# A change to a kernel

A Trainium2 kernel in raw Bass. Each change is traced through the code before it is run; then its result is given, and at the end why.

## The inputs

From the reference program:

~~~python
kernel_name = 'mk_hybrid_d1_jaxref_r8_591ad9'
~~~

The reference program's inputs, by name, type and shape:

~~~text
L0_attn_a_hidden_states: float32 [8, 512, 128]
L0_attn_a_ln_weight: float32 [128]
L0_attn_a_ln_bias: float32 [128]
L0_attn_a_k_weight: float32 [512, 128]
L0_attn_a_q_weight: float32 [512, 128]
L0_attn_a_bias: float32 [128]
L0_attn_b_w_qkv: float32 [384, 128]
L0_attn_b_w_out: float32 [128, 128]
L0_ffn_gate_w: float32 [128, 8]
L0_ffn_gate_b: float32 [8]
L0_ffn_w1: float32 [8, 128, 512]
L0_ffn_b1: float32 [8, 512]
L0_ffn_w2: float32 [8, 512, 128]
L0_ffn_b2: float32 [8, 128]
L0_ffn_ws1: float32 [128, 512]
L0_ffn_bs1: float32 [512]
L0_ffn_ws2: float32 [512, 128]
L0_ffn_bs2: float32 [128]
~~~

## The kernel

This version passes the check below. Parts that the changes do not touch are left out, as marked.

~~~python
from contextlib import ExitStack
import numpy as np
import concourse.bass as bass
from concourse import mybir
ALU = mybir.AluOpType
ACT = mybir.ActivationFunctionType
F32 = mybir.dt.float32
F16 = mybir.dt.float16
BF16 = mybir.dt.bfloat16
U32 = mybir.dt.uint32
I32 = mybir.dt.int32
AX = mybir.AxisListType
RMAX = bass.bass_isa.ReduceOp.max
P = 128
LN_EPS = 1e-5
HEADS, HEAD_DIM = 16, 8
E = 8
TPG = 4
GT = TPG * P
HB = 4
# ... lines 21 to 26 left out
GUARD = float((1e-12 * np.pi ** 9) ** 2)
CHUNKS = 8
# ... lines 29 to 34 stand in the diff
    engine.wait_ge(semaphore, value)
def settle(engine, passed):
    engine.sem_inc(passed, 1)
def steps(engine, count, unroll, parts, table=None):
    most = max(lag for lag, _ in parts)
    first = unroll * (1 + -(-max(0, most - 1) // unroll)) if unroll > 2 else 2 * -(-(most + 1) // 2)
    loops = max(0, (count - first) // unroll)
    def straight(s):
        for lag, part in parts:
            u = s - lag
            if 0 <= u < count:
                part(u, u // unroll, u % unroll, *(table(u, 1) if table else ()))
    if loops < 2:
        for s in range(count + most):
            straight(s)
        return
    for s in range(first):
        straight(s)
    with engine.Fori(0, loops) as i:
        known = {}
        for k in range(unroll):
            for lag, part in parts:
                c = (k - lag) % unroll
                h = i + (first + k - lag - c) // unroll
                if table and k - lag not in known:
                    known[k - lag] = table(i * unroll + (first + k - lag), 1)[0]
                part(h * unroll + c, h, c, *([known[k - lag]] if table else ()))
    for s in range(first + loops * unroll, count + most):
        straight(s)
def build(nc, x_in, ln_w, ln_b, k_w, q_w, a_bias, w_qkv, w_out, gate_w, gate_b,
          w1, b1, w2, b2, ws1, bs1, ws2, bs2, out):
    B, S, D = x_in.shape
    NG = B * S // GT
    NT = NG * TPG
    TOK = NT * P
    assert D == P and S == GT
# ... lines 71 to 74 left out
    HT = NT // 2
    PADS = E + SPARE
# ... lines 77 to 82 stand in the diff
    with ctx:
        def sb(name, shape, dt=F32):
            return ctx.enter_context(nc.sbuf_tensor(name, shape, dt))
        def sem(name):
            return ctx.enter_context(nc.semaphore(name))
        X = sb("X", [P, NT, D])
        big = sb("big", [P, NA * 1024])
# ... lines 90 to 92 left out
        def carve(shape):
            n = int(np.prod(shape))
            ap = big[:, carved[0]:carved[0] + n]
            carved[0] += n
            names = "abcd"[:len(shape)]
            sizes = dict(zip(names, shape))
            return ap.rearrange(f"p ({' '.join(names)}) -> p {' '.join(names)}", **sizes)
        QT = sb("QT", [P, TOK])
        XT = QT[:].bitcast(F16).rearrange("p (g c t) -> p g c t", g=NG, c=2)
        W1H, W1L = sb("W1H", [P, WE], F16), sb("W1L", [P, WE], F16)
        W2H, W2L = sb("W2H", [P, WE], F16), sb("W2L", [P, WE], F16)
        KW, KT, QW = sb("KW", [P, HB, D]), sb("KT", [P, HB * P]), sb("QW", [P, HB, D])
        WQKV, WQKVT = sb("WQKV", [P, 3, D]), sb("WQKVT", [P, 3 * D])
        WO, WOT = sb("WO", [P, D]), sb("WOT", [P, D])
# ... lines 107 to 117 stand in the diff
        chain_on = sb("chain_on", [P, E, NT // 2])
        unit_no = sb("unit_no", [P, UNITS])
        iota_i = sb("iota_i", [P, UNITS], I32)
        dest = sb("dest", [P, NT, 2], I32)
# ... lines 122 to 125 left out
        INV1, INV2, INVG, SB = (scl[:, i:i + 1] for i in range(4, 8))
# ... lines 127 to 131 left out
        PB = sb("PB", [P, 2, HB, GT])
        quarters = PB[:].rearrange("p r b t -> p (r b t)")
        XN = quarters[:, 0:2 * GT].rearrange("p (r t d) -> p r t d", r=2, t=TPG)
# ... lines 135 to 140 left out
        XR = quarters.bitcast(F16).rearrange("p (t n) -> p t n", t=NT)
        XHL = carve([4 * TPG * ROW]).bitcast(F16).rearrange("p (r t c n) -> p r t c n", r=4, t=TPG, c=2)
        HF = SC
        pad_rows = carve([PADS * RS_TILES * ROW // 2]).bitcast(F16).rearrange("p (e r n) -> p e r n",
                                                                              e=PADS, r=RS_TILES)
        parts_at = carved[0]
        XNG = carve([2, TPG, D])
        carved[0] = parts_at
# ... lines 149 to 155 stand in the diff
        DD, TH = sb("DD", [P, NT]), sb("TH", [P, NT])
        IXF, SLF = sb("IXF", [P, NT, 2]), sb("SLF", [P, NT, 2])
        PM = sb("PM", [P, NT, E], BF16)
        D1 = sb("D1", [P, E, HT])
# ... lines 160 to 169 left out
        SLT = CB2
# ... lines 171 to 182 left out
        QF, KF = carve([2, GT]), carve([2, TPG, D])
        QP, KP = carve([2, GT]), carve([2, TPG, D])
        QM, KM = YSQ, RN
        VF = carve([2, TPG, D + 1])
# ... lines 187 to 189 left out
        OT = carve([2, GT])
        assert carved[0] <= NA * 1024, carved[0]
        PA = [ctx.enter_context(nc.psum_tensor(f"PA{i}", [P, 1024], F32)) for i in range(2)]
        PBk = [ctx.enter_context(nc.psum_tensor(f"PB{i}", [P, 512], F32)) for i in range(2)]
        PC = [ctx.enter_context(nc.psum_tensor(f"PC{i}", [P, 512], F32)) for i in range(2)]
# ... lines 195 to 201 left out
        b_read = [sem(f"b_read{i}") for i in range(2)]
# ... lines 203 to 208 left out
        for layer in range(2):
# ... lines 210 to 228 left out
        def read(ring, part, slot, n):
            return used(ring, part, slot) + n + 1
        names = """x_first x_second kw_loaded small_loaded w1_loaded w2_loaded consts_made
            scales_made peak_made amax_made amax_reduced gate_split bias_scaled w_hi w_split
            k_squares k_prepared k_rs k_normed setup_t wot_copied pool_passed act_passed dve_passed
            bn_done stat_step var_ready root_ready xn_done
            yt_a ysq_a norm_a qt_a bias_added
            s_ready u_ready r_ready
# ... lines 237 to 243 stand in the diff
            tail_loaded0 tail_loaded1 tail_loaded2 tail_loaded3 tail_loaded4 tail_loaded5
            rh_ready gelu_done rhh_ready rhl_ready ro_ready dst_ready out_done
            result_stored0 result_stored1 result_stored2 result_stored3 result_stored4 result_stored5
            yg_loaded0 yg_loaded1 yg_loaded2 yg_loaded3 x_moe1 x_moe
            l_xt l_q_ready l_kv_ready l_qe l_ke l_qf l_kf l_vf
# ... lines 249 to 255 stand in the diff
        tail_loaded = [s[f"tail_loaded{i}"] for i in range(RING)]
        yg_loaded = [s[f"yg_loaded{i}"] for i in range(4)]
# ... lines 258 to 261 left out
        def z_slot(n):
            at = (n + NA - CHUNKS + 1) % NA
# ... lines 264 to 276 left out
        block = ctx.enter_context(nc.Block())
        @block.sync
        def _(sp):
            grouped = X[:].rearrange("p (g t) d -> p g t d", t=TPG)
            for half, name in enumerate(("x_first", "x_second")):
                mine = slice(half * NG // 2, (half + 1) * NG // 2)
                sp.dma_start(grouped[:, mine, :, :], x_view[:, mine, :, :]).then_inc(s[name], 16)
            sp.dma_start(KW[:], k_w.rearrange("(b p) d -> p b d", p=P)).then_inc(s["kw_loaded"], 16)
            small = [(LNW[:], ln_w.unsqueeze(1)), (LNB[:], ln_b.unsqueeze(1)),
                     (ABIAS[:], a_bias.partition_broadcast(P)), (GB[:], gate_b.partition_broadcast(P)),
                     (GWT[:], gate_w), (QW[:], q_w.rearrange("(b p) d -> p b d", p=P)),
# ... lines 288 to 297 stand in the diff
            sp.dma_start(w2_stage[:, 0:E * HB * P].rearrange("p (e h d) -> p e h d", e=E, h=HB),
# ... lines 299 to 304 stand in the diff
                for e in range(E):
                    row = sp.value_load(PADI[0:1, e:e + 1], min_val=0, max_val=E * REGION - RU)
                    sp.dma_start(routed[bass.ds(row, RU), :].rearrange("(r p) n -> p r n", p=P),
                                 pad_rows[:, e, :, :].bitcast(I32)).then_inc(s["pads_stored"], 16)
                if layer == 0:
                    for t in range(SPARE):
                        r0 = E * REGION + t * RU
                        sp.dma_start(routed[r0:r0 + RU, :].rearrange("(r p) n -> p r n", p=P),
                                     pad_rows[:, E + t, :, :].bitcast(I32)).then_inc(s["pads_stored"], 16)
                sp.wait_ge(s["pads_stored"], 16 * (E * (layer + 1) + SPARE))
                for k in range(4):
                    sp.wait_ge(scattered[k], 16 * 2 * TPG * (NG // 4) * (layer + 1))
                def load_rows(u, h, k):
                    wait(sp, s["rh_ready"], layer * UNITS + u - RING + 1)
                    wait(sp, s["dst_ready"], layer * UNITS + u - RING + 1)
# ... lines 320 to 322 left out
                    sp.dma_start_transpose(XT2[:, k, :, :], unit[:, 0:2 * P]).then_inc(xt_turned[k], 16)
# ... lines 324 to 327 left out
                for k in range(RING):
                    sp.wait_ge(result_stored[k], 16 * RS_TILES * turns(layer + 1, k))
                def load_results(g, h, k):
                    wait(sp, s["x_moe"], layer * NG + g - 3)
                    sp.dma_start(YG[:, bass.ds(k, 1), :],
                                 results_view[:, bass.ds(g, 1), :]).then_inc(yg_loaded[k], 16)
# ... lines 334 to 341 left out
        def _(pool):
            made = [0]
            def const(ins):
                made[0] += 1
                ins.then_inc(s["consts_made"], 1)
                pool.wait_ge(s["consts_made"], made[0])
# ... lines 348 to 351 left out
            const(pool.affine_select(out=ident[:], in_=ident[:], compare_op=ALU.not_equal, fill=1.0,
                                     base=0, pattern=[[-1, P]], channel_multiplier=1))
# ... lines 354 to 356 left out
            const(pool.affine_select(out=before[:], in_=onesb[:], compare_op=ALU.is_gt, fill=0.0,
                                     base=0, pattern=[[1, P]], channel_multiplier=-1))
            heads = mask[:, 0:D].rearrange("p (h e) -> p h e", h=HEADS)
            const(pool.memset(mask[:], 1.0))
            for view, inner in ((heads, [[0, HEAD_DIM]]), (mask[:, D:D + HEADS], [])):
                const(pool.affine_select(out=view, in_=view, compare_op=ALU.is_ge, fill=0.0, base=0,
                                         pattern=[[-HEAD_DIM, HEADS]] + inner, channel_multiplier=1))
                const(pool.affine_select(out=view, in_=view, compare_op=ALU.is_ge, fill=0.0,
                                         base=HEAD_DIM - 1, pattern=[[HEAD_DIM, HEADS]] + inner,
                                         channel_multiplier=-1))
            const(pool.iota(iota_i[:, 0:E], pattern=[[1, E]], base=0, channel_multiplier=0))
            const(pool.tensor_copy(iota_e[:, 0, :], iota_i[:, 0:E]))
            const(pool.tensor_scalar(region_of[:], iota_e[:, 0, :], float(REGION), None, ALU.mult))
            const(pool.memset(chain_on[:], 1.0))
            const(pool.memset(chain_on[:, :, 0:1], 0.0))
            const(pool.iota(iota_i[:], pattern=[[1, UNITS]], base=0, channel_multiplier=0))
            const(pool.tensor_copy(unit_no[:], iota_i[:]))
# ... lines 374 to 379 stand in the diff
            pool.wait_ge(s["k_squares"], HB)
            pool.tensor_scalar(kss[:], kss[:], 1e-24, None, ALU.max).then_inc(s["k_prepared"], 1)
# ... lines 382 to 385 left out
            def add_bias(g, h, k):
                pool.wait_ge(s["xn_done"], TPG * (g + 1))
                pool.tensor_tensor(out=X[:, bass.ds(g * TPG, TPG), :], in0=X[:, bass.ds(g * TPG, TPG), :],
                                   in1=ABIAS[:].unsqueeze(1).to_broadcast([P, TPG, D]),
                                   op=ALU.add).then_inc(s["bias_added"], 1)
            pool.wait_ge(s["scales_made"], SCALE_STEPS)
            for c in range(CHUNKS):
# ... lines 393 to 399 stand in the diff
                    return
# ... lines 401 to 409 left out
            pool.wait_ge(s["at_ready"], NA)
            pool.memset(pad_rows[:], 0.0).then_inc(s["pads_made"], 1)
            pool.wait_ge(s["pads_made"], 1)
            pool.iota(pad_rows[:, :, :, AT_DEST:AT_GATE].bitcast(I32),
                      pattern=[[RU, PADS], [P, RS_TILES], [0, 1]], base=2 * TOK,
                      channel_multiplier=1).then_inc(s["pads_made"], 1)
# ... lines 416 to 438 left out
        def _(act):
# ... lines 440 to 443 left out
            for b in range(HB):
                act.activation(junk[:, b, :], KW[:, b, :], ACT.Square,
# ... lines 446 to 452 stand in the diff
                act.activation(QT[:, bass.ds(g * GT, GT)], PBk[k][:], ACT.Identity, scale=LNW[:],
                               bias=LNB[:]).then_inc(b_read[k], 1)
# ... lines 455 to 459 left out
            act.wait_ge(s["consts_made"], CONSTS)
# ... lines 461 to 509 left out
            for layer in range(2):
# ... lines 511 to 540 left out
                def turn(g, h, k, half):
                    n = layer * NG + g
                    act.wait_ge(s["xt_ready"], n + 1)
                    act.activation(XT[:, bass.ds(g, 1), :, :].rearrange("p a c t -> p (a c t)"),
                                   PBk[k][:].bitcast(F16), ACT.Copy).then_inc(b_read[k], 1)
                def shared_gelu(n, h, k, early=False):
# ... lines 547 to 551 left out
                    for b in range(2):
                        col = E * HB + 2 * (k % 2) + b
                        ins = act.activation(HF[:, k, b * GT:(b + 1) * GT], PA[k % 2][:, b * GT:(b + 1) * GT],
                                             ACT.Gelu, scale=INV1, bias=B1T[:, col:col + 1])
                    ins.then_inc(a_read[k % 2], 1)
                root(roots(1 + 2 * layer))
                wait(act, s["hl_ready"], layer * NA)
                wait(act, s["rhl_ready"], layer * UNITS)
                wait(act, s["h1_ready"], layer * NA)
# ... lines 561 to 564 left out
                for half in range(2):
                    steps(act, NG // 2, 2, of_half(half, (0, hi_part), (1, turn)))
                    act.wait_ge(s["gap_ready"], 2 * layer + half + 1)
                    tiles = slice(half * HT, (half + 1) * HT)
# ... lines 569 to 581 stand in the diff
                    g, slot = 2 * h + k // 2, k // 2
# ... lines 583 to 591 stand in the diff
                    wait(act, s["rhl_ready"], m - 2)
                    settle(act, s["act_passed"])
                    for b in range(HB):
                        ins = act.activation(HF[:, k % 3, b * RU:(b + 1) * RU], up_out(k, b),
                                             ACT.Gelu, scale=INV1, bias=B1T[:, bass.ds(b1_at + b, 1)])
                    ins.then_inc(s["gelu_done"], 1)
                act.wait_ge(s["table_ready"], layer + 1)
                act.wait_ge(s["hl_ready"], (layer + 1) * NA)
                steps(act, UNITS, RING, [(0, routed_gelu)],
                      table_values(mybir.EngineType.Activation, UB, HB))
        @block.tensor
        def _(pe):
            pe.wait_ge(s["consts_made"], CONSTS)
            pe.wait_ge(s["k_normed"], HB)
# ... lines 606 to 612 stand in the diff
            nb = (E + 1) * HB
            pe.transpose(PC[0][:, 0:nb], B1R[:], ident[0:nb, 0:nb]).then_inc(s["setup_t"], 1)
            def query_turn(g, h, k):
                pe.wait_ge(s["xn_done"], TPG * (g + 1))
                wait(pe, b_read[k], used("B", "query", k) + h)
                for t in range(TPG):
                    last = pe.transpose(PBk[k][:, t * P:(t + 1) * P], XN[:, k, t, :], ident[:])
                last.then_inc(s["yt_a"], 1)
# ... lines 621 to 624 left out
            def score(n, h, k):
# ... lines 626 to 628 left out
                for b in range(2):
                    blk = 2 * (k % 2) + b
                    last = pe.matmul(PA[k % 2][:, b * GT:(b + 1) * GT], KT[:, blk * P:(blk + 1) * P],
                                     QT[:, bass.ds(g * GT, GT)])
                last.then_inc(s["s_ready"], 1)
            pe.wait_ge(b_read[0], 1)
# ... lines 635 to 640 left out
            def value(n, h, k):
# ... lines 642 to 646 left out
                for t in range(TPG):
                    for b in range(HB):
                        last = pe.matmul(PC[slot][:, t * D:(t + 1) * D], PB[:, slot, b, t * P:(t + 1) * P],
# ... lines 650 to 652 left out
            for layer in range(2):
                if layer:
                    part = "linear"
                    def lin_kv(g, h, k):
                        pe.wait_ge(b_read[k], read("B", part, k, 2 * h))
                        wait(pe, a_read[k], used("A", part, k) + 3 * h)
                        for t in range(TPG):
                            last = pe.matmul(PA[k][:, t * 2 * D:(t + 1) * 2 * D],
# ... lines 661 to 665 left out
                    def lin_state(g, h, k):
# ... lines 667 to 669 left out
                        for t in range(TPG):
                            last = pe.matmul(PBk[k][:, 0:D + 1], KF[:, k, t, :], VF[:, k, t, :],
                                             start=(t == 0), stop=(t == TPG - 1))
                        last.then_inc(s["l_state"], 1)
                    def lin_out(g, h, k):
# ... lines 675 to 677 left out
                        for t in range(TPG):
                            last = pe.matmul(PA[k][:, t * 256:t * 256 + D + HEADS],
                                             QF[:, k, t * P:(t + 1) * P], KVM[:, k, :])
                        last.then_inc(s["l_out"], 1)
                    def lin_turn_out(g, h, k):
                        pe.wait_ge(a_read[k], read("A", part, k, 3 * h + 1))
                        for t in range(TPG):
                            last = pe.transpose(PA[k][:, t * P:(t + 1) * P], OB2[:, k, t, :], ident[:])
                        last.then_inc(s["l_ot"], 1)
                    def lin_turn_x(g, h, k):
                        pe.wait_ge(s["xn_done"], 2 * NT + TPG * (g + 1))
                        wait(pe, b_read[k], used("B", part, k) + 2 * h)
                        for t in range(TPG):
                            last = pe.transpose(PBk[k][:, t * P:(t + 1) * P], XN[:, k, t, :], ident[:])
                        last.then_inc(s["l_xt"], 1)
                    def lin_project(g, h, k):
                        pe.wait_ge(a_read[k], read("A", part, k, 3 * h + 2))
                        wait(pe, c_read[k], used("C", part, k) + 2 * h + 1)
                        for t in range(TPG):
                            last = pe.matmul(PC[k][:, t * D:(t + 1) * D], OT[:, k, t * P:(t + 1) * P], WOT[:])
# ... lines 698 to 701 left out
                def turn(g, h, k, half):
# ... lines 703 to 706 left out
                    for c in range(2):
                        for t in range(TPG):
                            o = c * GT + t * P
                            last = pe.transpose(t16[:, o:o + P],
# ... lines 711 to 713 left out
                def gate(g, h, k, half):
# ... lines 715 to 717 left out
                    for t in range(TPG):
                        for i, (c, w) in enumerate(((0, 0), (0, 1), (1, 0), (1, 1))):
                            x = XT[:, bass.ds(g, 1), c, t * P:(t + 1) * P].rearrange("p a t -> p (a t)")
                            last = pe.matmul(PC[k][:, t * E:(t + 1) * E], x, GS[:, w, :],
                                             start=(i == 0), stop=(i == 3))
                    last.then_inc(s["gate_ready"], 1)
                sp_ = f"shared{layer}"
                def shared_up(n, h, k, early=False):
# ... lines 726 to 729 left out
                    for b in range(2):
# ... lines 731 to 735 left out
                        last = pe.matmul(o, W1L[:, c:c + P], xh, start=False, stop=True)
                    last.then_inc(s["h1_ready"], 1)
# ... lines 738 to 740 left out
                pe.wait_ge(s["bias_scaled"], 1)
                for half in range(2):
                    steps(pe, NG // 2, 2, of_half(half, (1, turn), (2, gate)))
                    for n in range(half * EARLY // 2, (half + 1) * EARLY // 2):
                        shared_up(n, 0, n, early=True)
                    pe.wait_ge(s["pm_ready"], 2 * layer + half + 1)
                    pm = PM[:, half * HT:(half + 1) * HT, :].rearrange("p t e -> p (t e)")
                    for ring, weights, done in ((0, onesb, "counts_ready"), (1, before, "places_ready")):
                        wait(pe, c_read[ring], used("C", f"route{layer}{'ab'[half]}", ring))
                        pe.matmul(PC[ring][:, 0:HT * E], weights[:], pm).then_inc(s[done], 1)
                def gate_turn(n, h, k):
# ... lines 752 to 761 stand in the diff
                        return
                    slot, m = k // 2, layer * NA + n
                    pe.wait_ge(s["hl_ready"], m + 1)
                    wait(pe, c_read[slot], used("C", sp_, slot) + h)
                    pe.wait_ge(b_read[slot], read("B", sp_, slot, h))
                    for t in range(TPG):
                        o = PC[slot][:, t * D:(t + 1) * D]
                        for b in range(HB):
                            c = (E * HB + b) * P
                            hh, hl = HH[:, slot, b, t * P:(t + 1) * P], HL[:, slot, b, t * P:(t + 1) * P]
# ... lines 772 to 780 stand in the diff
                    wait(pe, s["gelu_done"], m - 2)
                    xh, xl = XT2[:, k, 0, :], XT2[:, k, 1, :]
                    for b in range(HB):
                        o = up_out(k, b)
                        at = bass.ds(pe.snap(w_at + b * P), P)
                        pe.matmul(o, W1H[:, at], xh, start=True, stop=False)
                        pe.matmul(o, W1H[:, at], xl, start=False, stop=False)
                        last = pe.matmul(o, W1L[:, at], xh, start=False, stop=True)
                    last.then_inc(s["rh_ready"], 1)
                def routed_down(u, h, k, w_at):
# ... lines 791 to 794 left out
                    for r in range(RS_TILES):
                        o = down_out(k)[:, r * D:(r + 1) * D]
                        for b in range(HB):
                            rows = slice(b * RU + r * P, b * RU + (r + 1) * P)
                            hh, hl = HH3[:, k % 3, rows], HL3[:, k % 3, rows]
                            at = blocks[b]
                            pe.matmul(o, hh, W2H[:, at], start=(b == 0), stop=False)
                            pe.matmul(o, hl, W2H[:, at], start=False, stop=False)
                            last = pe.matmul(o, hh, W2L[:, at], start=False, stop=(b == HB - 1))
                    last.then_inc(s["ro_ready"], 1)
# ... lines 805 to 808 left out
        def _(dve):
# ... lines 810 to 820 left out
                def step(ins):
                    stat_steps[0] += 1
                    ins.then_inc(s["stat_step"], 1)
                    dve.wait_ge(s["stat_step"], stat_steps[0])
# ... lines 825 to 876 left out
            dve.wait_ge(s["consts_made"], CONSTS)
            def setup_copies():
                dve.wait_ge(s["setup_t"], 1)
                dve.tensor_copy(KT[:], PBk[0][:]).then_inc(b_read[0], 1)
                dve.wait_ge(s["setup_t"], 2)
                dve.tensor_copy(WOT[:], PBk[1][:, 3 * P:4 * P]).then_inc(s["wot_copied"], 1)
                dve.tensor_copy(WQKVT[:], PBk[1][:, 0:3 * P]).then_inc(b_read[1], 1)
# ... lines 884 to 890 stand in the diff
                dve.tensor_reduce(amax[:, 3:4], B1T[:], AX.X, ALU.max,
                                  apply_absolute_value=True).then_inc(s["amax_made"], 1)
            statistics(0, setup_copies, small_peaks)
            def largest_weights(n):
                stage = (w1_stage, w2_stage)[n // 2]
                for i in range(PIECES):
                    at = n % 2 * PIECES + i
                    dve.tensor_reduce(peaks[:, n // 2, at:at + 1], stage[:, at * PIECE:(at + 1) * PIECE], AX.X,
                                      ALU.max, apply_absolute_value=True).then_inc(s["peak_made"], 1)
            PIECES, PIECE = NG // 2, WE // NG
            def scales():
                dve.wait_ge(s["amax_reduced"], 1)
                made = [0]
                def scale(ins):
                    made[0] += 1
                    ins.then_inc(s["scales_made"], 1)
# ... lines 907 to 909 left out
                scale(dve.scalar_tensor_tensor(bound, scl[:, 8:9], 1.02 * D, amaxr[:, 3:4], ALU.mult, ALU.add))
# ... lines 911 to 915 left out
                scale(dve.tensor_scalar(INVG, scl[:, 10:11], 2.0 ** -14 / X_SCALE, None, ALU.mult))
# ... lines 917 to 923 stand in the diff
                                         ALU.subtract).then_inc(s["gate_split"], 1)
            def weight_rest(c):
                lo, hi, stage, scale_ = ((W1L, W1H, w1_stage, S1), (W2L, W2H, w2_stage, S2))[c // (CHUNKS // 2)]
                part_ = weight_part(c)
                dve.wait_ge(s["w_hi"], c + 1)
                dve.scalar_tensor_tensor(lo[:, part_], stage[:, part_], scale_, hi[:, part_], ALU.mult,
                                         ALU.subtract).then_inc(s["w_split"], 1)
# ... lines 931 to 937 left out
            for n in range(NA + 4):
# ... lines 939 to 952 left out
                if n >= 4:
# ... lines 954 to 959 stand in the diff
                                         ALU.mult).then_inc(s["p3_ready"], 1)
# ... lines 961 to 966 left out
            def add_values(n, h, k):
# ... lines 968 to 972 left out
                for t in range(TPG):
                    row = X[:, bass.ds(g * TPG + t, 1), :].rearrange("p a d -> p (a d)")
                    last = dve.scalar_tensor_tensor(row, PC[slot][:, t * D:(t + 1) * D],
                                                    RX[:, slot, t:t + 1], row, ALU.mult, ALU.add)
                last.then_inc(c_read[slot], 1)
# ... lines 978 to 982 left out
            for layer in range(2):
                sp_ = f"shared{layer}"
                if layer:
                    part = "linear"
# ... lines 987 to 1048 left out
                def routing(half):
                    letter = "ab"[half]
                    rt, n = f"route{layer}{letter}", [(2 * layer + half) * ROUTE_STEPS]
                    first, done = half * HT, 2 * layer + half + 1
                    mine = slice(first, first + HT)
                    def step(*several):
                        for ins in several:
                            n[0] += 1
                            ins.then_inc(s["route_step"], 1)
                        dve.wait_ge(s["route_step"], n[0])
# ... lines 1059 to 1082 left out
                    dve.tensor_tensor(PADF[:], EX[:, :, HT - 1], tiles[:, :, HT - 1],
                                      ALU.add).then_inc(c_read[0], 1)
                    dve.wait_ge(s["places_ready"], done)
                    dve.tensor_tensor(PLACE, PC[1][:, 0:HT * E].rearrange("p (t e) -> p t e", t=HT),
                                      EX.rearrange("p e t -> p t e"), ALU.add).then_inc(c_read[1], 1)
# ... lines 1088 to 1091 left out
                    for c in range(2):
                        ins = dve.tensor_reduce(SLF[:, mine, c], SLT[:, c, :, :], AX.X, ALU.add)
                        if c == 0:
                            step(ins)
                    ins.then_inc(s["routed_out_ready"], 1)
                    assert n[0] == done * ROUTE_STEPS, n[0]
                    dve.wait_ge(s["routed_out_ready"], done)
                def rows(g):
# ... lines 1100 to 1102 left out
                    dve.tensor_copy(XHL[:, slot, :, :, 0:2 * P], XR[:, xg(g), :].unsqueeze(2).to_broadcast(
                        [P, TPG, 2, 2 * P])).then_inc(s["rows_ready"], 1)
                    dve.tensor_copy(XHL[:, slot, :, :, AT_DEST:AT_GATE].bitcast(I32),
                                    dest[:, xg(g), :].unsqueeze(3)).then_inc(s["rows_ready"], 1)
# ... lines 1107 to 1112 stand in the diff
                    g = 2 * h + k // 2
                    wait(dve, s["y_ready"], layer * NG + g - 1)
                    b = slice(2 * (k % 2), 2 * (k % 2) + 2)
# ... lines 1116 to 1118 left out
                    dve.scalar_tensor_tensor(HL[:, slot, b, :], hf, SH, HH[:, slot, b, :], ALU.mult,
                                             ALU.subtract).then_inc(s["hl_ready"], 1)
                def shared_add(n, h, k):
# ... lines 1122 to 1125 left out
                    dve.scalar_tensor_tensor(X[:, xg(g), :], PC[slot][:].rearrange("p (t d) -> p t d", t=TPG),
                                             INV2, X[:, xg(g), :], ALU.mult, ALU.add).then_inc(c_read[slot], 1)
                def table():
                    n = [layer * TABLE_STEPS]
                    def step(ins):
                        n[0] += 1
                        ins.then_inc(s["table_step"], 1)
                        dve.wait_ge(s["table_step"], n[0])
# ... lines 1134 to 1151 left out
                    step(dve.tensor_reduce(UR[one], by_unit, AX.X, ALU.add))
                    step(dve.scalar_tensor_tensor(UR[one], unit_no[one], float(RU), UR[one], ALU.mult, ALU.add))
                    step(dve.tensor_scalar(UW[one], UE[one], float(E - 1), float(HB * P), ALU.min, ALU.mult))
                    step(dve.tensor_scalar(UB[one], UE[one], float(E - 1), float(HB), ALU.min, ALU.mult))
                    assert n[0] == (layer + 1) * TABLE_STEPS
                    dve.tensor_copy(URI[one], UR[one]).then_inc(s["table_ready"], 1)
                def later_rows(n, h, k):
# ... lines 1159 to 1164 stand in the diff
                gates = ((0, normalise), (1, lo_part), (3, logits))
                steps(dve, NG // 2, 2, of_half(0, *gates))
# ... lines 1167 to 1179 stand in the diff
                    dve.tensor_copy(DG[:, k, :, :].rearrange("p r n -> p (r n)"),
                                    TAIL[:, k, :, :].bitcast(U32).rearrange("p r n -> p (r n)")).then_inc(
                                        s["dst_ready"], 1)
                def routed_split(u, h, k):
# ... lines 1184 to 1189 left out
                    dve.scalar_tensor_tensor(HL3[:, k % 3, :], HF[:, k % 3, 0:HB * RU], SH, HH3[:, k % 3, :],
                                             ALU.mult, ALU.subtract).then_inc(s["rhl_ready"], 1)
# ... lines 1192 to 1202 left out
                def combine(g, h, k):
# ... lines 1204 to 1208 left out
                    dve.tensor_tensor(x, y[:, :, 0, :], x, ALU.add).then_inc(s["x_moe1"], 1)
# ... lines 1210 to 1239 left out
~~~

## The check

Each version is built for the chip and then run in the instruction-level simulator with its race detector on. The run must end, and the outputs must be finite and agree with the reference within bounds. A version can fail by a data race, a semaphore race, a deadlock, NaN or inf, wrong values, a read of memory that it has not written, or a refusal by the build. The simulator fills memory that was never written with NaN and refuses most reads of bytes that still belong to an earlier tile.

## Change 1, to the kernel above

~~~diff
--- before.py
+++ after.py
@@ -29,6 +29,7 @@
 RS_TILES = 2
 RU = RS_TILES * P
 RING = 6
+TERMS = ((0, 0), (0, 1), (0, 2), (1, 0), (1, 1), (2, 0))
 def wait(engine, semaphore, value):
     if isinstance(value, int) and value <= 0:
         return
@@ -77,6 +78,7 @@
     NA = 2 * NG
     EARLY = 4
     WE = (E + 1) * HB * P
+    KB = len(TERMS) * (E + 1)
     routed = nc.dram_tensor("routed_rows", [E * REGION + SPARE * RU, ROW // 2], I32).ap()
     results = nc.dram_tensor("expert_results", [2 * TOK + PADS * RU, D], F32).ap()
     ctx = ExitStack()
@@ -107,11 +109,13 @@
         GWT, GB = sb("GWT", [P, E]), sb("GB", [P, E])
         GS = sb("GS", [P, 2, E], F16)
         B1R, B1T = sb("B1R", [(E + 1) * HB, P]), sb("B1T", [P, (E + 1) * HB])
-        B2A = sb("B2A", [E + 1, D])
+        B2A = sb("B2A", [KB, D])
+        B2S = sb("B2S", [KB, D], BF16)
+        term_of = sb("term_of", [P, len(TERMS)])
         LNW, LNB = sb("LNW", [P, 1]), sb("LNB", [P, 1])
         ABIAS = sb("ABIAS", [P, D])
         ident, onesf = sb("ident", [P, P]), sb("onesf", [P, P])
-        identh = sb("identh", [P, P], F16)
+        identh, identb = sb("identh", [P, P], F16), sb("identb", [P, P], BF16)
         onesb, before = sb("onesb", [P, P], BF16), sb("before", [P, P], BF16)
         mask = sb("mask", [P, D + HEADS])
         iota_e, region_of = sb("iota_e", [P, 1, E]), sb("region_of", [P, E])
@@ -149,7 +153,9 @@
         HH = carve([2 * HB * GT // 2]).bitcast(F16).rearrange("p (r b t) -> p r b t", r=2, b=HB)
         HL = carve([2 * HB * GT // 2]).bitcast(F16).rearrange("p (r b t) -> p r b t", r=2, b=HB)
         HHF, HLF = HH.rearrange("p r b t -> p r (b t)"), HL.rearrange("p r b t -> p r (b t)")
-        CBS, CT = carve([2, TPG, E + 1]), carve([2, TPG, P])[0:E + 1]
+        CB6 = carve([NT * KB // 2]).bitcast(BF16).rearrange("p (t n) -> p t n", t=NT)
+        CT = carve([2 * TPG * P // 2]).bitcast(BF16).rearrange("p (r t n) -> p r t n", r=2, t=TPG)[0:KB]
+        CBR = sb("CBR", [P, NT // 2, E + 1])
         SLQ = sb("SLQ", [P, 4, TPG, 2], U32)
         GW = sb("GW", [P, NT, 2])
         CB = sb("CB", [P, NT, E + 1])
@@ -237,7 +243,7 @@
             at_ready sq_ready p3_ready s6_ready p9_ready o_ready ss_ready rx_ready
             xh_ready xl_ready xt_ready gate_ready route_step pm_ready counts_ready places_ready
             gap_ready th_ready routed_out_ready rows_ready
-            cbs_ready cbt_ready scattered0 scattered1 scattered2 scattered3
+            cb_parts cbt_ready b2_loaded b2_steps scattered0 scattered1 scattered2 scattered3
             h1_ready hh_ready hl_ready y_ready
             table_step table_ready pads_made pads_stored
             xt_turned0 xt_turned1 xt_turned2 xt_turned3 xt_turned4 xt_turned5
@@ -249,7 +255,8 @@
             l_state l_kvm l_out l_nrm l_rnr l_ot l_fin ones_made stored""".split()
         s = {n: sem(n) for n in names}
         ROUTE_STEPS = 2 * HT + 14
-        CONSTS, SCALE_STEPS, TABLE_STEPS = 23, 10, 14
+        GATE_STEPS = 5
+        CONSTS, SCALE_STEPS, TABLE_STEPS, SMALL = 30, 10, 14, 10
         def roots(norm):
             return norm + 2
         xt_turned = [s[f"xt_turned{i}"] for i in range(RING)]
@@ -288,10 +295,10 @@
                      (WQKV[:], w_qkv.rearrange("(b p) d -> p b d", p=P)), (WO[:], w_out),
                      (B1R[0:E * HB, :], b1.rearrange("e (h p) -> (e h) p", p=P)),
                      (B1R[E * HB:(E + 1) * HB, :], bs1.rearrange("(h p) -> h p", p=P)),
-                     (B2A[0:E, :], b2), (B2A[E:E + 1, :], bs2.rearrange("(a d) -> a d", a=1))]
+                     ]
             for dst, src in small:
                 sp.dma_start(dst, src).then_inc(s["small_loaded"], 16)
-            assert len(small) == 12
+            assert len(small) == SMALL
             sp.dma_start(w1_stage[:, 0:E * HB * P].rearrange("p (e n) -> p e n", e=E),
                          w1.rearrange("e d n -> d e n")).then_inc(s["w1_loaded"], 16)
             sp.dma_start(w1_stage[:, E * HB * P:WE], ws1).then_inc(s["w1_loaded"], 16)
@@ -299,6 +306,11 @@
                          w2.rearrange("e (h p) d -> p e h d", p=P)).then_inc(s["w2_loaded"], 16)
             sp.dma_start(w2_stage[:, E * HB * P:WE].rearrange("p (h d) -> p h d", h=HB),
                          ws2.rearrange("(h p) d -> p h d", p=P)).then_inc(s["w2_loaded"], 16)
+            for i in range(len(TERMS)):
+                at = i * (E + 1)
+                sp.dma_start(B2A[at:at + E, :], b2).then_inc(s["b2_loaded"], 16)
+                sp.dma_start(B2A[at + E:at + E + 1, :],
+                             bs2.rearrange("(a d) -> a d", a=1)).then_inc(s["b2_loaded"], 16)
             for layer in range(2):
                 sp.wait_ge(s["table_ready"], layer + 1)
                 sp.wait_ge(s["pads_made"], 2)
@@ -374,6 +386,15 @@
             const(pool.iota(dest[:], pattern=[[2 * GT, NG], [2, TPG], [1, 2]], base=0,
                             channel_multiplier=2 * TPG))
             const(pool.memset(CB[:], 1.0))
+            const(pool.tensor_copy(identb[:], ident[:]))
+            const(pool.memset(term_of[:], 1.0))
+            const(pool.affine_select(out=term_of[:], in_=term_of[:], compare_op=ALU.is_ge, fill=0.0, base=0,
+                                     pattern=[[-(E + 1), len(TERMS)]], channel_multiplier=1))
+            const(pool.affine_select(out=term_of[:], in_=term_of[:], compare_op=ALU.is_ge, fill=0.0, base=E,
+                                     pattern=[[E + 1, len(TERMS)]], channel_multiplier=-1))
+            for a, b in ((0, 3), (0, 5), (1, 4)):
+                const(pool.tensor_tensor(out=term_of[:, a:a + 1], in0=term_of[:, a:a + 1],
+                                         in1=term_of[:, b:b + 1], op=ALU.add))
             assert made[0] == CONSTS, made[0]
             def power(dst, src, n):
                 return pool.tensor_tensor(out=dst, in0=src, in1=halfneg[:].to_broadcast([P, n]), op=ALU.pow)
@@ -393,7 +414,7 @@
                 hi, stage, scale_ = ((W1H, w1_stage, S1), (W2H, w2_stage, S2))[c // (CHUNKS // 2)]
                 part_ = weight_part(c)
                 pool.tensor_scalar(hi[:, part_], stage[:, part_], scale_, None, ALU.mult).then_inc(s["w_hi"], 1)
-            pool.wait_ge(s["small_loaded"], 16 * 12)
+            pool.wait_ge(s["small_loaded"], 16 * SMALL)
             steps(pool, NG, 2, [(0, add_bias)])
             def x_scale(n, h, k):
                 if k % 2 == 0:
@@ -446,7 +467,7 @@
                                accum_out=kss[:, b:b + 1]).then_inc(s["k_squares"], 1)
             def query_affine(g, h, k):
                 act.wait_ge(s["yt_a"], g + 1)
-                act.wait_ge(s["small_loaded"], 16 * 12)
+                act.wait_ge(s["small_loaded"], 16 * SMALL)
                 wait(act, s["norm_a"], g - 1)
                 act.activation(YSQ[:, k, :], PBk[k][:], ACT.Square, scale=LNW[:],
                                bias=LNB[:]).then_inc(s["ysq_a"], 1)
@@ -569,13 +590,6 @@
                     act.activation(TH[:, tiles], DD[:, tiles], ACT.Tanh, scale=0.5).then_inc(s["th_ready"], 1)
                     for n in range(half * EARLY // 2, (half + 1) * EARLY // 2):
                         shared_gelu(n, 0, n, early=True)
-                def gates_slot(n, h, k):
-                    if k % 2:
-                        return
-                    g, slot = 2 * h + k // 2, k // 2
-                    wait(act, s["cbt_ready"], layer * NG + g - 1)
-                    act.activation(CBS[:, slot, :, :], CB[:, bass.ds(g * TPG, TPG), :],
-                                   ACT.Copy).then_inc(s["cbs_ready"], 1)
                 def turn_gates(n, h, k):
                     if k % 2:
                         return
@@ -583,9 +597,9 @@
                     act.wait_ge(s["cbt_ready"], layer * NG + g + 1)
                     wait(act, s["y_ready"], layer * NG + g - 1)
                     act.activation(CT[:, slot, :, :].rearrange("p t c -> p (t c)"),
-                                   PBk[slot][0:E + 1, :], ACT.Copy).then_inc(b_read[slot], 1)
+                                   PBk[slot][:].bitcast(BF16)[0:KB, 0:GT], ACT.Copy).then_inc(b_read[slot], 1)
                 act.wait_ge(s["routed_out_ready"], 2 * (layer + 1))
-                steps(act, NA, 4, [(0, gates_slot), (0, shared_gelu), (1, turn_gates)])
+                steps(act, NA, 4, [(0, shared_gelu), (1, turn_gates)])
                 def routed_gelu(u, h, k, b1_at):
                     m = layer * UNITS + u
                     act.wait_ge(s["rh_ready"], m + 1)
@@ -606,7 +620,7 @@
             for b in range(HB):
                 last = pe.transpose(PBk[0][:, b * P:(b + 1) * P], KW[:, b, :], ident[:])
             last.then_inc(s["setup_t"], 1)
-            pe.wait_ge(s["small_loaded"], 16 * 12)
+            pe.wait_ge(s["small_loaded"], 16 * SMALL)
             for b in range(3):
                 pe.transpose(PBk[1][:, b * P:(b + 1) * P], WQKV[:, b, :], ident[:])
             pe.transpose(PBk[1][:, 3 * P:4 * P], WO[:], ident[:]).then_inc(s["setup_t"], 1)
@@ -752,10 +766,11 @@
                     if k % 2:
                         return
                     g, slot = 2 * h + k // 2, k // 2
-                    pe.wait_ge(s["cbs_ready"], layer * NG + g + 1)
+                    pe.wait_ge(s["cb_parts"], (2 * layer + g // (NG // 2) + 1) * GATE_STEPS)
                     wait(pe, b_read[slot], used("B", sp_, slot) + h)
                     for t in range(TPG):
-                        last = pe.transpose(PBk[slot][0:E + 1, t * P:(t + 1) * P], CBS[:, slot, t, :], ident[:])
+                        last = pe.transpose(PBk[slot][:].bitcast(BF16)[0:KB, t * P:(t + 1) * P],
+                                            CB6[:, g * TPG + t, :], identb[:])
                     last.then_inc(s["cbt_ready"], 1)
                 def shared_down(n, h, k):
                     if k % 2 == 0:
@@ -772,9 +787,13 @@
                             pe.matmul(o, hh, W2H[:, c:c + P], start=(b == 0), stop=False)
                             pe.matmul(o, hh, W2L[:, c:c + P], start=False, stop=False)
                             pe.matmul(o, hl, W2H[:, c:c + P], start=False, stop=False)
-                        last = pe.matmul(o, CT[:, slot, t, :], B2A[:], start=False, stop=True)
+                        last = pe.matmul(o, CT[:, slot, t, :], B2S[:], start=False, stop=True)
                     last.then_inc(s["y_ready"], 1)
-                steps(pe, NA, 4, [(0, shared_up), (1, gate_turn), (2, shared_down)])
+                for n in range(NA + 2):
+                    for lag, part in ((0, shared_up), (1, gate_turn), (2, shared_down)):
+                        u = n - lag
+                        if 0 <= u < NA:
+                            part(u, u // 4, u % 4)
                 def routed_up(u, h, k, w_at):
                     m = layer * UNITS + u
                     pe.wait_ge(xt_turned[k], 16 * (turns(layer, k) + h + 1))
@@ -884,7 +903,7 @@
                 dve.wait_ge(s["setup_t"], 3)
                 dve.tensor_copy(B1T[:], PC[0][:, 0:(E + 1) * HB]).then_inc(c_read[0], 1)
             def small_peaks():
-                dve.wait_ge(s["small_loaded"], 16 * 12)
+                dve.wait_ge(s["small_loaded"], 16 * SMALL)
                 dve.tensor_reduce(amax[:, 2:3], GWT[:], AX.X, ALU.max,
                                   apply_absolute_value=True).then_inc(s["amax_made"], 1)
                 dve.wait_ge(c_read[0], 1)
@@ -917,7 +936,6 @@
                 scale(dve.scalar_tensor_tensor(INV2, scl[:, 9:10], 2.0 ** -29, bound, ALU.mult, ALU.mult))
                 scale(dve.tensor_tensor(SB, S2, SH, ALU.mult))
                 assert made[0] == SCALE_STEPS
-                dve.tensor_scalar(B2A[:], B2A[:], SB[0:E + 1], None, ALU.mult).then_inc(s["bias_scaled"], 1)
                 dve.tensor_scalar(GS[:, 0, :], GWT[:], SG, None, ALU.mult).then_inc(s["gate_split"], 1)
                 dve.wait_ge(s["gate_split"], 1)
                 dve.scalar_tensor_tensor(GS[:, 1, :], GWT[:], SG, GS[:, 0, :], ALU.mult,
@@ -954,6 +972,25 @@
                     tangent(n - 4, (n - 4) // 4, (n - 4) % 4)
                 if n % 2 == 0 and 0 < g <= NG:
                     query(g - 1, (g - 1) // 2, (g - 1) % 2)
+            def bias_parts():
+                steps_ = [0]
+                rest, part_ = CBR[:].rearrange("p t e -> p (t e)")[0:KB, 0:D], B2S[:]
+                def step(ins):
+                    steps_[0] += 1
+                    ins.then_inc(s["b2_steps"], 1)
+                    dve.wait_ge(s["b2_steps"], steps_[0])
+                dve.wait_ge(s["b2_loaded"], 16 * 2 * len(TERMS))
+                step(dve.tensor_scalar(B2A[:], B2A[:], SB[0:KB], None, ALU.mult))
+                step(dve.tensor_copy(part_, B2A[:]))
+                step(dve.tensor_scalar(rest, part_, term_of[0:KB, 0:1], None, ALU.mult))
+                step(dve.tensor_tensor(B2A[:], B2A[:], part_, ALU.subtract))
+                for i in (1, 2):
+                    step(dve.tensor_copy(part_, B2A[:]))
+                    step(dve.scalar_tensor_tensor(rest, part_, term_of[0:KB, i:i + 1], rest, ALU.mult, ALU.add))
+                    if i == 1:
+                        step(dve.tensor_tensor(B2A[:], B2A[:], part_, ALU.subtract))
+                dve.tensor_copy(part_, rest).then_inc(s["bias_scaled"], 1)
+            bias_parts()
             def third(n, h, k):
                 dve.wait_ge(s["sq_ready"], n + 1)
                 dve.scalar_tensor_tensor(RR[:, k, :], RR[:, k, :], HALF_PI, SC[:, k, :], ALU.add,
@@ -1107,6 +1144,26 @@
                     dve.tensor_copy(XHL[:, slot, :, :, AT_GATE:ROW].bitcast(F32),
                                     GW[:, xg(g), :].unsqueeze(3)).then_inc(s["rows_ready"], 1)
                     dve.tensor_copy(SLQ[:, slot, :, :], SLF[:, xg(g), :]).then_inc(s["rows_ready"], 1)
+                def gate_parts(half):
+                    done = [(2 * layer + half) * GATE_STEPS]
+                    mine = slice(half * HT, (half + 1) * HT)
+                    def step(ins):
+                        done[0] += 1
+                        ins.then_inc(s["cb_parts"], 1)
+                        dve.wait_ge(s["cb_parts"], done[0])
+                    def block(first, n):
+                        at = first * (E + 1)
+                        return CB6[:, mine, at:at + n * (E + 1)].rearrange("p t (c e) -> p t c e", c=n)
+                    def times(a, n):
+                        return a.unsqueeze(2).to_broadcast([P, HT, n, E + 1])
+                    if half == 0:
+                        wait(dve, s["cbt_ready"], layer * NG)
+                    step(dve.tensor_copy(block(0, 3), times(CB[:, mine, :], 3)))
+                    step(dve.tensor_tensor(CBR[:], CB[:, mine, :], CB6[:, mine, 0:E + 1], ALU.subtract))
+                    step(dve.tensor_copy(block(3, 2), times(CBR[:], 2)))
+                    step(dve.tensor_tensor(CBR[:], CBR[:], CB6[:, mine, 3 * (E + 1):4 * (E + 1)], ALU.subtract))
+                    step(dve.tensor_copy(CB6[:, mine, 5 * (E + 1):KB], CBR[:]))
+                    assert done[0] == (2 * layer + half + 1) * GATE_STEPS
                 def shared_split(n, h, k):
                     m, slot = layer * NA + n, k // 2
                     dve.wait_ge(a_read[k % 2], read("A", sp_, k % 2, 2 * h + k // 2))
@@ -1159,6 +1216,9 @@
                     if isinstance(n, int) and n in rows_at:
                         rows(rows_at[n])
                 rows_at = {1: 5, 3: 6, 6: 7}
+                def later_gates(n, h, k):
+                    if isinstance(n, int) and n == 4:
+                        gate_parts(1)
                 def later_table(n, h, k):
                     if isinstance(n, int) and n == 7:
                         table()
@@ -1167,13 +1227,14 @@
                 routing(0)
                 rows(0)
                 rows(1)
+                gate_parts(0)
                 steps(dve, NG // 2, 2, of_half(1, *gates))
                 rows(2)
                 rows(3)
                 routing(1)
                 rows(4)
                 wait(dve, s["rhl_ready"], layer * UNITS)
-                steps(dve, NA, 4, [(3, shared_add), (0, later_rows), (0, shared_split), (0, later_table)])
+                steps(dve, NA, 4, [(3, shared_add), (0, later_rows), (0, shared_split), (0, later_gates), (0, later_table)])
                 def routed_dest(u, h, k):
                     dve.wait_ge(tail_loaded[k], 16 * (turns(layer, k) + h + 1))
                     wait(dve, result_stored[k], 16 * RS_TILES * (turns(layer, k) + h))
~~~

### Trace

1. Diff by hunk.
 - `TERMS` has six pairs and `KB = 6*9 = 54`.
 - `B2A` becomes [54,128] f32. New: `B2S` bf16, `term_of`, `identb`, `CBR`.
 - In `big`, `CBS`/`CT` become `CB6` (bf16) and `CT` (bf16, 54 partitions).
 - Semaphores: `cbs_ready` goes; `cb_parts`, `b2_loaded`, `b2_steps` come. `CONSTS` 30, `SMALL` 10, `GATE_STEPS` 5.
 - SP: two bias loads leave `small`, twelve go to `b2_loaded`.
 - Pool: seven constants. ACT: `gates_slot` removed, `turn_gates` reads bf16 PSUM.
 - PE: bf16 transposes, bf16 bias matmul, `steps` replaced by a Python loop.
 - DVE: the scaling of `B2A` leaves `scales`; `bias_parts`, `gate_parts(0)`, `gate_parts(1)` are added.

2. Counts. Added constants: `identb` 1, memset 1, affine_select 2, additions 3, so 23+7=30. The small list is LNW, LNB, ABIAS, GB, GWT, QW, WQKV, WO and two B1R, which is 10. The four printed waits and the assert use `SMALL`. `b2_loaded` gets 6*2*16=192, the value waited for, so only the full total passes. `bias_parts` makes 1+1+1+1, then 3 for i=1 and 2 for i=2: 9 steps, each waited on at its own count.

3. Does `term_of` select the right rows? The first select keeps p-9i>=0, the second keeps 8+9i-p>=0, so column i is 1 on partitions 9i..9i+8. Adding columns 3 and 5 into 0, and 4 into 1, gives blocks {0,3,5}, {1,4}, {2}. The second members of `TERMS` are 0,1,2,0,1,0: the same sets. `const` waits after each Pool instruction, so the in-place additions read landed data.

4. `bias_parts` arithmetic. `B2A` is scaled, then `part_` is its bf16 rounding, `rest = part_*col0`, `B2A -= part_`, and so on for columns 1 and 2. Each row of `rest` holds one bf16 value, so the final copy is exact. `rest` is the first 128 of HT*9 elements in `CBR`; with `rows_at` reaching 7 and NG=8, NT=32 and HT=16, giving 144. It fits. All operands are SBUF and start at partition 0. `SB` is written by the last `scale` call; the helper's own wait is in a left-out line. Pool's `scales_made` wait by itself does not order DVE, but the passing code also read SB right there.

5. Could the moved `bias_scaled` hang PE? PE waits for it after the attention values, before routing. DVE reaches `bias_parts` after the tangent loop, and it needs only SP's loads, which are issued with no wait before the `table_ready` loop. No cycle forms. B2S has no later writer.

6. `gate_parts` values. Blocks 0..2 hold bf16(CB); CBR = CB - that; blocks 3 and 4 hold bf16(CBR); CBR loses block 3 (columns 27..35); block 5 (columns 45..53) holds the rest. First members are 0,0,0,1,1,2: equal to `TERMS`. The dropped products are of third order or smaller, about 2^-24 relative. Broadcast shapes are [128,16,3,9] and [128,16,2,9], three free dims. There are five steps, matching the assert.

7. `cb_parts` values. Layer 0: half 0 ends at 5, half 1 at 10; layer 1: 15 and 20. PE at g=0 waits for (0+0+1)*5=5, at g=3 for 5, at g=4 for 10; layer 1, g=7 waits for 20. Only DVE increments and each step is waited on, so every threshold has one meaning.

8. Does `later_gates` run? DVE's `steps` has most=3, unroll 4: first=4*(1+1)=8, loops=(16-8)//4=2. Calls with lag 0 see integer n 0..7, so n==4 hits once. PE needs 10 at step 9 (n=8). DVE reaches step 4 using up results of n=4 and additions of n=1, which PE issues by steps 4 and 3. PE is not behind its own wait there, so this does not deadlock.

9. Overwrite of CB6. Layer 1's first `gate_parts` write is guarded by `wait(dve, s["cbt_ready"], layer * NG)`=8, all of layer 0's turns. Half 1 writes other tiles than PE reads for g<4. The CT slot keeps `y_ready` at g-1. The removed `gates_slot` wait guarded only CBS, which is gone.

10. Does early `gate_parts(0)` hit live bytes of `big`? `HH` starts at `parts_at` and HH+HL take 4096 words; XNG covers only the first 1024 of them, so CB6 lies beyond XNG while half 1's gates still run. Attention and linear tenants: `routing(0)` waits for `counts_ready`, which PE posts after all its values or linear stages, hence after their producers. `rows(0)` already writes `big` at this point. Other carves are left out.

11. PSUM and operand rules. The transpose takes bf16 [128,54] with bf16 identity into bf16 [54,128]; the Trainium skill's PSUM page says a transpose writes the input dtype uncast, and that narrow pairs land right when runs are even and start on 4 bytes. Offsets t*128 elements are 256-byte steps, lengths 128. Total 512 bf16, 1 KiB of the bank; ACT reads `[0:KB, 0:GT]` at any dtype, which is allowed. `b_read` orders bank reuse. The bias matmul has K=54, both operands bf16, adding to fp32 PSUM with start=False inside the same group.

12. PE loop replacement. Order equals `straight(s)` for s=0..17, with h=u//4. It rebinds `part`, which the linear closures read late, yet `part = "linear"` is set again at layer 1 before they run, and the loop of that layer follows them. The integer path of the helpers already served n=0..7.

13. Space. `big`: 72+1024=1096 words becomes 864+512=1376, +280 words (1120 bytes, 35*32, so later 32-byte alignment holds). SBUF grows by about 1.1 KiB. Totals cannot be formed from the printed lines. Two more semaphores net.

14. CBR reuse. The last bias copy reads `rest` unwaited; layer 0's second gate step writes CBR much later, after DVE has waited on many later DVE completions (`route_step`), and that queue is strict FIFO.

15. Weighing. No fault follows from the printed lines. The riskiest access is `gate_parts` writing CB6 in `big`, closed across layers by `wait(dve, s["cbt_ready"], layer * NG)` and within a layer by the `cb_parts` wait on PE. Remaining risk lies in the unseen carves and capacity. The forecast is a pass.

Verdict before the run: it passes the check (chance of passing: 82 in 100).

### Result

The version passed the check. It also gave the right result on a Trainium2 chip.

## Why change 1 passed

A near version deadlocked:

~~~text
DeadlockException: Deadlock detected!
simulate(): machine quiescent with 23 timeline(s) still parked — deadlock:
  core 0 I-11023: parked on SemWait { wait: SyncWait { sync_type: semaphore, id: 109, ant_name: Some("small_loaded"), wait_mode: sem_ge_imm, wait_value: Some(192), wait_reg: None }, receive_overhead_ns: 7 }
  core 0 I-1318: parked on SemWait { wait: SyncWait { sync_type: semaphore, id: 115, ant_name: Some("amax_made"), wait_mode: sem_ge_imm, wait_value: Some(3), wait_reg: None }, receive_overhead_ns: 35 }
[cut]
~~~

From that version to this one:

~~~diff
--- before.py
+++ after.py
@@ -904,5 +904,5 @@
                 dve.tensor_copy(B1T[:], PC[0][:, 0:(E + 1) * HB]).then_inc(c_read[0], 1)
             def small_peaks():
-                dve.wait_ge(s["small_loaded"], 16 * 12)
+                dve.wait_ge(s["small_loaded"], 16 * SMALL)
                 dve.tensor_reduce(amax[:, 2:3], GWT[:], AX.X, ALU.max,
                                   apply_absolute_value=True).then_inc(s["amax_made"], 1)
~~~

The change takes two bias loads out of `small` and leaves ten, each adding 16 to `small_loaded`, so the semaphore ends at 160. Every wait on it must fall from `16 * 12` to 160. This version does so on Pool, ACT, PE and DVE with `16 * SMALL`, and `assert len(small) == SMALL` ties the constant to the list. The twelve new loads signal `b2_loaded` and cannot fill the old count.

The near version differs only in `dve.wait_ge(s["small_loaded"], 16 * 12)` in `small_peaks`. Its message shows I-11023 parked on `small_loaded` at 192, which ten loads cannot reach. I-1318, parked on `amax_made` at 3, is likely a consumer of the maxima that `small_peaks` produces after that wait. The deciding rule comes from the code's counts and the message: a wait above the total of all increments never ends.

The gate data is ordered as well. PE waits for `cb_parts` at 5, 10, 15 and 20, and DVE reaches each value after five steps. In layer 1, `gate_parts` overwrites `CB6` only after `wait(dve, s["cbt_ready"], layer * NG)`.

The trace in hindsight. The forecast was right. Step 2 decided it: it counted ten small loads, found the four printed waits using `SMALL`, and matched 192 on `b2_loaded` to twelve loads. Step 15 named `CB6` as the riskiest access and did not rank the small-load count, which the near version shows to be the fragile place. Step 4 rested on a left-out line for the wait after `SB`; steps 10 and 13 left other carves and the SBUF total open; NG=8 was inferred from `rows_at`. The pass settles that the build finds space, and that this run shows no fault in the `SB` read or the carved buffers.

To carry over. When loads are moved off a shared DMA semaphore, recount what remains, multiply by 16, and check the wait on every engine against that total, including waits inside small helper functions.
